# A change to a kernel

A Trainium2 kernel in Tile. Each change is traced through the code before it is run; then its result is given, and at the end why.

## The inputs

From the reference program:

~~~python
kernel_name = 'mk_conv_attn_hybrid_d2_conv_nchw128_9bfef1'
~~~

The reference program's inputs, by name, type and shape:

~~~text
x: float32 [4, 128, 64, 64]
L0_conv_seed_tok_w: float32 [8, 128]
L0_conv_seed_tok_b: float32 [8]
L0_conv_seed_detok_w: float32 [128, 8]
L0_conv_seed_detok_b: float32 [128]
L0_conv_sm_in_w: float32 [66, 8]
L0_conv_sm_in_b: float32 [66]
L0_conv_sm_conv_w: float32 [48, 3]
L0_conv_sm_conv_b: float32 [48]
L0_conv_sm_A_log: float32 [2]
L0_conv_sm_D: float32 [2]
L0_conv_sm_dt_bias: float32 [2]
L0_conv_sm_rms_w: float32 [16]
L0_conv_sm_out_w: float32 [8, 16]
L0_conv_cm_in_w: float32 [2, 196, 16]
L0_conv_cm_in_b: float32 [2, 196]
L0_conv_cm_conv_w: float32 [2, 160, 3]
L0_conv_cm_conv_b: float32 [2, 160]
L0_conv_cm_A_log: float32 [2, 4]
L0_conv_cm_D: float32 [2, 4]
L0_conv_cm_dt_bias: float32 [2, 4]
L0_conv_cm_rms_w: float32 [2, 32]
L0_conv_cm_out_w: float32 [2, 16, 32]
L0_conv_cross_W: float32 [8, 8]
L0_conv_norm1_w: float32 [128]
L0_conv_norm1_b: float32 [128]
L0_conv_norm2_w: float32 [128]
L0_conv_norm2_b: float32 [128]
L0_conv_fc1_w: float32 [256, 128]
L0_conv_fc1_b: float32 [256]
L0_conv_dw_w: float32 [256, 1, 3, 3]
L0_conv_dw_b: float32 [256]
L0_conv_fc2_w: float32 [128, 256]
L0_conv_fc2_b: float32 [128]
L0_conv_skip_scale: float32 [1]
L1_attn_Wq: float32 [128, 128]
L1_attn_bq: float32 [128]
L1_attn_Wk: float32 [128, 128]
L1_attn_bk: float32 [128]
L1_attn_Wv: float32 [128, 128]
L1_attn_bv: float32 [128]
L1_attn_gamma: float32 [128]
L1_attn_beta: float32 [128]
L1_attn_Wo: float32 [128, 128]
L1_attn_bo: float32 [128]
L1_ffn_router_w: float32 [128, 8]
L1_ffn_router_b: float32 [8]
L1_ffn_expert_w: float32 [8, 128, 128]
L1_ffn_expert_b: float32 [8, 128]
~~~

## The kernel

This version passes the check below. Parts that the changes do not touch are left out, as marked.

~~~python
from contextlib import ExitStack
from itertools import islice
import numpy as np
import concourse.bass as bass
import concourse.tile as tile
from concourse import mybir
from concourse.masks import make_identity
F32 = mybir.dt.float32
F32R = mybir.dt.float32r
U32 = mybir.dt.uint32
AF = mybir.ActivationFunctionType
ALU = mybir.AluOpType
AX = mybir.AxisListType
ENG = mybir.EngineType
PSUM = bass.MemoryType.PSUM
NBATCH, C, IMG = 4, 128, 64
L = IMG * IMG
LB = 512
NBLK = L // LB
Q = 64
NT = LB // Q
NU = NT // 2
NHEAD, HD = 4, 32
NEXP = 8
E_BUFS = 4
LNEXP = "natural_log_exp_and_others"
class Spec:
    def __init__(self, nh, n, nl, row0, rows):
        self.nh, self.n, self.nl = nh, n, nl
        self.row0, self.rows = row0, rows
        self.ng = nl // 4
        self.np = nl // 2
        self.di = nh * 8
        self.iB, self.iC, self.ix, self.iz, self.idt = 0, 384, 768, 1344, 1536
        self.nw = 1536 + 128 * self.np
SEED = Spec(nh=2, n=16, nl=4, row0=32, rows=8)
CASC = Spec(nh=4, n=64, nl=8, row0=16, rows=16)
MCOLS = ["bz", "bx", "bB", "bC", "wx0", "wx1", "wx2", "wB0", "wB1", "wB2", "wC0", "wC1",
         "wC2", "cx", "cB", "cC", "D", "rms", "bdt", "dtb", "alog"]
def pack_mamba(s, in_w, in_b, conv_w, conv_b, A_log, D, dt_bias, rms_w, out_w):
    di, n = s.di, s.n
    W = np.zeros((4, 2, 16, s.nw), np.float32)
# ... lines 43 to 47 left out
    def col(at, n):
        return slice(at, at + n)
# ... lines 50 to 67 left out
    W = W.reshape(128, -1)
    def put(name, stride, v):
        for o in range(0, 128, stride):
            cols[o:o + len(v), MCOLS.index(name)] = v
# ... lines 72 to 83 left out
def cat(parts):
    at, where, arrays = 0, {}, []
    for name, a in parts:
        a = np.asarray(a, np.float32).reshape(a.shape[0], -1)
        if a.shape[0] < 128:
            a = np.concatenate([a, np.zeros((128 - a.shape[0], a.shape[1]), np.float32)])
        where[name] = (at, at + a.shape[1])
        arrays.append(a)
        at += a.shape[1]
    return np.ascontiguousarray(np.concatenate(arrays, 1)), where
def constants():
# ... lines 95 to 104 left out
    parts = [
# ... lines 106 to 109 left out
        ("iota", np.tile(np.arange(NEXP), (128, 1))),
        ("reset", np.tile(np.arange(LB) % Q != 0, (128, 1))),
# ... lines 112 to 128 left out
    def lk(name):
        return np.asarray(a["L0_conv_" + name])
    def at(name):
        return np.asarray(a["L1_attn_" + name])
    def fk(name):
        return np.asarray(a["L1_ffn_" + name])
# ... lines 135 to 140 left out
    tok = np.zeros((128, 32), np.float32)
# ... lines 142 to 168 left out
    def __init__(self, t, where):
        self.t, self.where = t, where
    def __call__(self, name, rows=None):
        lo, hi = self.where[name]
        return self.t[:, lo:hi] if rows is None else self.t[rows, lo:hi]
class Shared:
    def __init__(self, nc, const, ident, eps, fix):
        self.nc, self.const, self.ident, self.eps = nc, const, ident, eps
        self.xp = []
        for i in range(4):
            xp = fix.tile([128, 2, 8, 48], F32, name=f"xp{i}")
            nc.gpsimd.memset(xp, 0.0)
            self.xp.append(xp)
        self.turn = 0
    def wide(self, name):
        return self.psd.tile([128, 2, LB], F32, tag="d", name=name)
def run(*gens):
    live = [[g, 0, n] for g, n in gens]
    while live:
        e = min(live, key=lambda e: (e[1] + 1) / e[2])
        try:
            next(e[0])
            e[1] += 1
        except StopIteration:
            live.remove(e)
def taps(x4, p, k):
    return x4[:, p, k:k + LB].rearrange("p (c u l) -> p c u l", c=2, l=Q)
def paired(d):
    return d.rearrange("p (u c l) -> p c u l", c=2, l=Q)
class Mamba:
    def __init__(self, sh, spec, name, w, cols, fix):
        self.sh, self.s, self.name = sh, spec, name
        nc, s = sh.nc, spec
        wc = fix.tile([128, 128 * s.ng + len(MCOLS)], F32, name="wc_" + name)
# ... lines 203 to 205 left out
        self.W = sh.wp.tile([128, 2048], F32R, tag="W", name="W_" + name)
        lo = slice(64, 128)
        for at in range(0, s.nw, LB):
            to = min(at + LB, s.nw)
            raw = sh.work.tile([128, 2, LB], F32, tag="e", bufs=E_BUFS, name="raw")[:, :, 0:to - at]
# ... lines 211 to 213 left out
            W = self.W[:, at:to]
            nc.vector.tensor_copy(W, raw[:, 0, :])
            nc.vector.tensor_sub(W[lo], raw[lo, 0, :], W[lo].bitcast(F32))
        self.bdt = fix.tile([128, 1], F32, name="bdt_" + name)
        nc.vector.tensor_add(self.bdt, self.col("bdt"), self.col("dtb"))
        self.A = fix.tile([128, 1], F32, name="A_" + name)
        nc.scalar.activation(self.A, self.col("alog"), AF.Exp)
        nc.vector.tensor_scalar(self.A, self.A, -1.0, None, ALU.mult)
        self.bias = {}
        for kind in "xBC":
            bs = fix.tile([128, 3], F32, name=f"bias{kind}_{name}")
# ... lines 225 to 229 left out
        self.halo = fix.tile([128, s.np, 2], F32, name="halo_" + name)
    def w(self, at):
        return self.W[:, at:at + 128]
    def col(self, name):
        i = MCOLS.index(name)
        return self.cols[:, i:i + 1]
    def reset(self):
        nc, s = self.sh.nc, self.s
        self.first = True
        nc.gpsimd.memset(self.halo, 0.0)
        self.last = self.sh.work.tile([128, s.np * 32], F32, tag="last_" + self.name, name="last0_" + self.name)
        nc.gpsimd.memset(self.last, 0.0)
    def silu(self, out, d, kind, first):
        nc, bs = self.sh.nc, self.bias[kind]
        nc.scalar.activation(out, d, AF.Silu, bias=bs[:, 2:3])
        if first:
            for i in range(2):
                nc.scalar.activation(out[:, :, i:i + 1], d[:, :, i:i + 1], AF.Silu, bias=bs[:, i:i + 1])
    PREP = 7
    def prep(self, it, hl):
        sh, s, nc = self.sh, self.s, self.sh.nc
        big, work, const = sh.big, sh.work, sh.const
# ... lines 252 to 255 left out
        x4 = big.tile([128, npr, LB + 2], F32R, tag="x4", name="x4")
# ... lines 257 to 273 left out
        u = work.tile([128, LB], F32, tag="u", bufs=1, name="u")
        nc.scalar.activation(u, pd, AF.Abs, bias=self.bdt)
        rl = work.tile([128, LB], F32, tag="rl", bufs=1, name="rl")
        nc.scalar.activation(rl, pd, AF.Relu, bias=self.bdt)
        yield
        nc.scalar.activation(u, u, AF.Exp, scale=-1.0)
        w1 = work.tile([128, LB], F32, tag="w1", bufs=1, name="w1")
        nc.vector.tensor_scalar(w1, u, 1.0, None, ALU.add)
        yield
        sd = work.tile([128, LB], F32, tag="sd", bufs=1, name="sd")
# ... lines 284 to 289 left out
        acs = work.tile([128, LB], F32, tag="acs", bufs=3, name="acs")
# ... lines 291 to 296 left out
        nc.scalar.activation(u, u, AF.Exp, scale=const("s_side"))
        nc.vector.tensor_mul(sd, sd, u)
        cde = work.tile([128, NT + 2], F32, tag="cde", name="cde")
# ... lines 300 to 303 left out
        cdx = work.tile([128, 16, NT + 2], F32, tag="cdx", bufs=1, name="cdx")
# ... lines 305 to 310 left out
        cds = work.tile([128, 16, NT + 2], F32, tag="cds", name="cds")
        nc.vector.tensor_copy(cds[:, 0:n, :].rearrange("p a t -> p (a t)"), pd)
        it["cds"] = cds
        pt = sh.ps("pt_sd").rearrange("s (u r) -> s u r", r=128)
# ... lines 315 to 317 left out
        for U in range(NU // 2):
            sdT = work.tile([128, ng, 8, 8], F32, tag="sdT", bufs=4, name="sdT")
# ... lines 320 to 324 left out
    FRONT = 8
    def front(self, it):
        sh, s, nc = self.sh, self.s, self.sh.nc
        big, work, const = sh.big, sh.work, sh.const
# ... lines 329 to 331 left out
        def rhs(p, k):
            return taps(x4, p, k)
        zs = big.tile([128, NU, ng, 2 * Q], F32, tag="zs", bufs=2, name="zs")
        xs = big.tile([128, NU, ng, 2 * Q], F32, tag="xs", bufs=1, name="xs")
        Bc = big.tile([128, npr, LB], F32, tag="Bc", bufs=1, name="Bc")
        Cc = big.tile([128, npr, LB], F32, tag="Cc", bufs=1, name="Cc")
        def by_tile(t):
            return t.rearrange("p u g x -> p g u x")
# ... lines 340 to 370 left out
        y = big.tile([128, NU, ng, 2 * Q], F32, tag="y", bufs=2, name="y")
        nc.scalar.activation(by_tile(y), d[:, 0:ng, :].rearrange("p g (u x) -> p g u x", u=NU), AF.Exp)
        cd = work.tile([128, 2, 16, 8, NU], F32, tag="cd", bufs=1, name="cd")
# ... lines 374 to 378 left out
        def pair(ap, u):
            return ap[:, 2 * u * Q:2 * (u + 1) * Q]
        gms, bTs, xds, xps = [], [], [], []
        for U in range(NU // 2):
# ... lines 383 to 387 left out
            bT = work.tile([128, 2, npr, 128], F32, tag="bT", name="bT")
# ... lines 389 to 396 left out
            xd = work.tile([128, ng, 8, 32], F32, tag="xd", name="xd")
# ... lines 398 to 420 left out
            gm = work.tile([128, 2, 2, 2, ng * Q], F32, tag="gm", bufs=4, name="gm")
# ... lines 422 to 428 left out
        S = sh.wide("ps_st").rearrange("p c (x u) -> p c x u", u=NU)[:, :, 0:m, :]
# ... lines 430 to 439 left out
        st = work.tile([128, 2, m, NU], F32, tag="st", bufs=1, name="st_" + self.name)
        prev = self.last
        for c in range(2):
            before = prev.rearrange("p (a d) -> p a d", d=8) if c == 0 else (
                st[:, 0, :, NU - 1].rearrange("p (a d) -> p a d", d=8))
            if c == 1 or not first:
                inj = work.tile([128, 16, 8], F32, tag="inj", bufs=1, name="inj")
# ... lines 447 to 452 left out
        self.last = work.tile([128, s.np * 32], F32, tag="last_" + self.name, name="last_" + self.name)
# ... lines 454 to 471 left out
    BACK = 13
    def back(self, it, out):
        sh, s, nc = self.sh, self.s, self.sh.nc
        work, const, ng = sh.work, sh.const, s.ng
# ... lines 476 to 479 left out
        def exponentials(u):
            U, i = divmod(u, 2)
            if i == 0:
                a3 = acs3[:, u:u + 2]
                rt = work.tile([128, 4, 2, 2, Q], F32, tag="rt", bufs=1, name="rt")
# ... lines 485 to 487 left out
                lt = work.tile([128, ng, 2, 2, Q], F32, tag="lt", bufs=1, name="lt")
# ... lines 489 to 502 left out
            for k in range(2):
                e = work.tile([128, 2, 4, ng * Q], F32, tag="e", bufs=E_BUFS, name="e")
                nc.scalar.activation(e.rearrange("s j h x -> s j (h x)"), ds[k][:, :, 0:256 * ng], AF.Exp)
                es[u].append(e)
        def within(u):
            U, i = divmod(u, 2)
            py = sh.psy.tile([128, 2, LB], F32, tag="y", name="py")
# ... lines 510 to 546 left out
        nc.scalar.activation(y, d, AF.Ln, bias=sh.eps, scale=4.0 / s.nh)
        nc.scalar.activation(y, y, AF.Exp, scale=-0.5)
# ... lines 549 to 557 left out
def rsqrt(nc, out, in_, eps):
    nc.scalar.activation(out, in_, AF.Ln, bias=eps)
    nc.scalar.activation(out, out, AF.Exp, scale=-0.5)
def layer_norm(nc, pool, ps, avg, out, x, eps, tag):
    pm = ps("ps_mean")
    nc.tensor.matmul(pm, lhsT=avg, rhs=x, start=True, stop=True)
    nc.vector.tensor_sub(out, x, pm)
    r = pool.tile([128, LB], F32, tag=tag, name="ln_r")
    nc.scalar.activation(r, out, AF.Square)
    pv = ps("ps_var")
    nc.tensor.matmul(pv, lhsT=avg, rhs=r, start=True, stop=True)
    r = pool.tile([128, LB], F32, tag=tag, name="ln_r")
    rsqrt(nc, r, pv, eps)
    nc.vector.tensor_mul(out, out, r)
    return r, pv
def group_norm(nc, const, fix, tmp, ps, x, eps):
    mean = fix.tile([128, NBATCH], F32, name="gn_mean")
    var = fix.tile([128, NBATCH], F32, name="gn_var")
    for b in range(NBATCH):
        xb = tmp.tile([128, L], F32, tag="gnx", name="gnx")
        (nc.sync if b % 2 == 0 else nc.scalar).dma_start(out=xb, in_=x[b])
        st = tmp.tile([128, NBLK, 6], F32, tag="bn", name="bn")
        for k in range(NBLK):
            nc.vector.bn_stats(st[:, k, :], xb[:, k * LB:(k + 1) * LB])
        mv = tmp.tile([128, 2], F32, tag="mv", name="mv")
# ... lines 583 to 587 left out
    shift = fix.tile([128, NBATCH], F32, name="gn_shift")
# ... lines 589 to 594 left out
    scale = fix.tile([128, NBATCH], F32, name="gn_scale")
# ... lines 596 to 598 left out
def blk(k):
    return slice(k * LB, (k + 1) * LB)
def layer0(tc, T, td, const, ident, eps, where, batches):
    nc = tc.nc
    with ExitStack() as ctx:
        fix = ctx.enter_context(tc.tile_pool(name="fix0", bufs=1))
        psw = ctx.enter_context(tc.tile_pool(name="psw", bufs=2, space=PSUM))
        dram = ctx.enter_context(tc.tile_pool(name="dram0", bufs=1, space=bass.MemoryType.DRAM))
        def ps(name):
            return psw.tile([128, LB], F32, tag="w", name=name)
        pbt = fix.tile(list(T["pb"].shape), F32, name="pb")
        nc.gpsimd.dma_start(out=pbt, in_=T["pb"])
        P = Cols(pbt, where["pb"])
        sh = Shared(nc, const, ident, eps, fix)
        with tc.tile_pool(name="gn", bufs=2) as tmp:
            lo, hi = where["const"]["grp"]
            grp = tmp.tile([128, 128], F32, name="grp")
            nc.gpsimd.dma_start(out=grp, in_=T["const"][:, lo:hi])
            scale, shift = group_norm(nc, lambda name: grp, fix, tmp, ps, T["x"], eps)
        h1 = [fix.tile([128, 10, 66], F32, name=f"h1_{i}") for i in range(2)]
        for t in h1:
            nc.gpsimd.memset(t, 0.0)
        wmix = fix.tile([128, 8, 16], F32, name="wmix")
        with tc.tile_pool(name="mixing", bufs=1) as tmp:
            ws = tmp.tile([128, 8], F32, name="ws")
            m = tmp.tile([128, 1], F32, name="ws_m")
            nc.vector.tensor_reduce(m, P("cross"), AX.X, ALU.max, negate=True)
            s = tmp.tile([128, 1], F32, name="ws_s")
# ... lines 627 to 631 left out
        bias2 = fix.tile([128, 1], F32, name="bias2")
        nc.vector.tensor_add(bias2, P("n2b"), P("detok_b"))
        work = ctx.enter_context(tc.tile_pool(name="work", bufs=2))
        big = ctx.enter_context(tc.tile_pool(name="big", bufs=2))
        sh.work, sh.big, sh.ps = work, big, ps
        sh.wp = ctx.enter_context(tc.tile_pool(name="wp", bufs=2))
        sh.psd = ctx.enter_context(tc.tile_pool(name="psd", bufs=2, space=PSUM))
        sh.psy = ctx.enter_context(tc.tile_pool(name="psy", bufs=1, space=PSUM))
        gfd = dram.tile([128, L], F32, name="gfd")
        def load(b, k):
            xin = work.tile([128, LB], F32, tag="xg", bufs=3, name="xin")
            nc.sync.dma_start(out=xin, in_=T["x"][b, :, blk(k)])
            return xin
        def normed(b, k):
            xg = load(b, k)
            nc.vector.tensor_scalar(xg, xg, scale[:, b:b + 1], shift[:, b:b + 1], ALU.mult, ALU.add)
            return xg
        def halves(x):
            hl = dram.tile([2, 128, LB], F32, tag="hl", bufs=8, name="hl")
            hi = work.tile([128, LB], F32R, tag="hi", bufs=1, name="hi")
            nc.scalar.copy(hi, x)
            lo = work.tile([128, LB], F32R, tag="lo", bufs=1, name="lo")
            nc.vector.tensor_sub(lo, x, hi.bitcast(F32))
            for i, t in enumerate((hi, lo)):
                nc.sync.dma_start(out=hl[i], in_=t.bitcast(F32))
            return hl
        mamba = {}
        def branch(name):
            if name not in mamba:
                mamba[name] = Mamba(sh, SEED if name == "seed" else CASC, name, T["w_" + name], T["c_" + name], fix)
            return mamba[name]
        class Seed:
            def __init__(self, k):
                self.k, self.i, self.last = k, None, False
            def prep(self):
# ... lines 667 to 673 left out
                    nc.tensor.matmul(pg[32 * b:32 * b + 32, :], lhsT=P("tok"), rhs=normed(b, k),
                                     start=True, stop=True)
                g = work.tile([128, LB], F32, tag="xg", bufs=3, name="g")
# ... lines 677 to 682 left out
            def done(self, po):
                gf = self.ys
                nc.vector.tensor_add(gf, po, gf)
                nc.sync.dma_start(out=gfd[:, blk(self.k)], in_=gf)
            def front(self):
                return self.m.front(self.it)
            def before(self):
                return gfd[:, blk(self.k)]
            def back(self):
                if self.i != 0:
                    self.ys = work.tile([128, LB], F32, tag="ys", name="ys")
                    nc.sync.dma_start(out=self.ys, in_=self.before())
                return self.m.back(self.it, self.done)
        sums, mids = {}, {}
        class Cascade(Seed):
            def __init__(self, b, i, k):
                self.b, self.i, self.k = b, i, k
                self.last = i == 1 and k == NBLK - 1
            def prep(self):
# ... lines 702 to 706 left out
                if i == 1:
                    if k == 0:
                        sums[b] = work.tile([128, NBLK], F32, tag="sums", name="sums")
# ... lines 710 to 718 left out
                r = work.tile([128, LB], F32, tag="sq", name="ln_r")
# ... lines 720 to 724 left out
                nc.vector.tensor_mul(xn, xn, r)
                nc.vector.tensor_scalar(xn, xn, P("n1w"), P("n1b"), ALU.mult, ALU.add)
                nc.sync.dma_start(out=td[b, :, blk(k)], in_=xn)
                yield
# ... lines 729 to 731 left out
            def before(self):
                return td[self.b, :, blk(self.k)]
            def done(self, po):
                b, k = self.b, self.k
                if self.i == 0:
                    mids[b, k] = halves(po)
                    return
                ys = self.ys
                nc.vector.scalar_tensor_tensor(ys, ys, P("skip"), po, ALU.mult, ALU.add,
                                               accum_out=sums[b][:, k:k + 1])
                nc.sync.dma_start(out=td[b, :, blk(k)], in_=ys)
        def ffn(b):
            outs, accs = {}, {}
            gmix = work.tile([128, 1], F32, tag="gmix", name="gmix")
            tot = work.tile([128, 1], F32, tag="tot", name="tot")
            nc.vector.tensor_reduce(tot, sums.pop(b), AX.X, ALU.add)
            pg = ps("ps_mix")[:, 0:1]
            nc.tensor.matmul(pg, lhsT=wmix.rearrange("p a b -> p (a b)"), rhs=tot, start=True, stop=True)
            nc.vector.tensor_scalar(gmix, pg, 1.0 / L, None, ALU.mult)
            yield
            def merge(k):
                y = work.tile([128, LB], F32, tag="outs", bufs=3, name="outs")
                outs[k] = y
                nc.sync.dma_start(out=y, in_=td[b, :, blk(k)])
                nc.vector.tensor_scalar(y, y, gmix, None, ALU.add)
                pm = ps("ps_mean")
                nc.tensor.matmul(pm, lhsT=const("avg"), rhs=y, start=True, stop=True)
                nc.vector.tensor_sub(y, y, pm)
                yield
                r = work.tile([128, LB], F32, tag="sq", name="ln_r")
# ... lines 762 to 764 left out
                gf = work.tile([128, LB], F32, tag="gf8", bufs=1, name="gf8")[0:8, :]
# ... lines 766 to 769 left out
                pd = ps("ps_det")
                nc.tensor.matmul(pd, lhsT=P("detok", slice(0, 8)), rhs=gf, start=True, stop=True)
                nc.vector.scalar_tensor_tensor(y, y, P("n2w"), pd, ALU.mult, ALU.add)
                xg = normed(b, k)
                nc.vector.scalar_tensor_tensor(y, y, bias2, xg, ALU.add, ALU.add)
                yield
            def conv(k):
                w1 = P("fc1").rearrange("p (g o) -> p g o", g=2)
                accs[k] = []
                for g in range(2):
                    h = h1[g]
                    if k == 0:
                        nc.gpsimd.memset(h[:, 0, :], 0.0)
                    if k == NBLK - 1:
                        nc.gpsimd.memset(h[:, 9, :], 0.0)
                    b1 = P("fc1_b")[:, g:g + 1]
                    ph = ps("ps_h")
                    nc.tensor.matmul(ph, lhsT=w1[:, g, :], rhs=outs[k], start=True, stop=True)
                    nc.vector.tensor_scalar(h[:, 1:9, 1:65], ph.rearrange("p (r w) -> p r w", w=IMG),
                                            b1, None, ALU.add)
                    for row, src, at in ((0, k - 1, LB - IMG), (9, k + 1, 0)):
                        if not 0 <= src < NBLK:
                            continue
                        ph = ps("ps_hh")[:, 0:IMG]
                        nc.tensor.matmul(ph, lhsT=w1[:, g, :], rhs=outs[src][:, at:at + IMG],
                                         start=True, stop=True)
                        nc.vector.tensor_scalar(h[:, row, 1:65], ph, b1, None, ALU.add)
                    acc = work.tile([128, LB], F32, tag="acc", name="acc")
                    a3 = acc.rearrange("p (r w) -> p r w", w=IMG)
                    for i in range(9):
                        tap = h[:, i // 3:i // 3 + 8, i % 3:i % 3 + IMG]
                        w = P("dw")[:, 9 * g + i:9 * g + i + 1]
                        if i == 0:
                            nc.vector.tensor_scalar(a3, tap, w, P("dw_b")[:, g:g + 1], ALU.mult, ALU.add)
                        else:
                            nc.vector.scalar_tensor_tensor(a3, tap, w, a3, ALU.mult, ALU.add)
                        if i == 4:
                            yield
                    accs[k].append(acc)
                    yield
            def close(k):
                acc = accs.pop(k)
                for a in acc:
                    nc.scalar.activation(a, a, AF.Gelu_apprx_tanh)
# ... lines 814 to 819 left out
                t = work.tile([128, LB], F32, tag="ys", name="t")
                nc.vector.scalar_tensor_tensor(t, pf, P("fc2_b"), outs[k], ALU.add, ALU.add)
                nc.gpsimd.tensor_add(t, t, xin)
                nc.sync.dma_start(out=td[b, :, blk(k)], in_=t)
                yield
            for k in range(NBLK + 2):
                if k < NBLK:
                    yield from merge(k)
                if k > 1:
                    yield from close(k - 2)
                if 0 < k <= NBLK:
                    yield from conv(k - 1)
        FFN = 1 + 8 * NBLK
        ctx.enter_context(tc.manual_schedule(engines={ENG.Activation}))
        items = [Seed(k) for k in range(NBLK)]
        every = [(b, k) for b in batches for k in range(NBLK)]
        for n in range(len(every) + 2):
            if n < len(every):
# ... lines 838 to 841 left out
        for s in range(-1, len(items) + 1):
# ... lines 843 to 847 left out
            if s + 1 < len(items):
                gens.append((items[s + 1].prep(), Mamba.PREP + 4))
            if pending is not None:
                gens.append((islice(pending, 5), 5))
# ... lines 852 to 857 left out
def layer1(tc, T, td, const, ident, eps, where, out, batches):
    nc = tc.nc
    NQT = L // 128
    LEAD = 44
    with ExitStack() as ctx:
        fix = ctx.enter_context(tc.tile_pool(name="fix1", bufs=1))
        kvp = ctx.enter_context(tc.tile_pool(name="kv", bufs=3))
        work = ctx.enter_context(tc.tile_pool(name="work1", bufs=2))
        dram = ctx.enter_context(tc.tile_pool(name="dram1", bufs=2, space=bass.MemoryType.DRAM))
        psm = ctx.enter_context(tc.tile_pool(name="psm", bufs=2, space=PSUM))
        pss = ctx.enter_context(tc.tile_pool(name="pss1", bufs=2, space=PSUM))
        psa = ctx.enter_context(tc.tile_pool(name="psa", bufs=1, space=PSUM))
        def ps(name):
            return psm.tile([128, LB], F32, tag="m", name=name)
        pct = fix.tile(list(T["pc"].shape), F32, name="pc")
        nc.scalar.dma_start(out=pct, in_=T["pc"])
        P = Cols(pct, where["pc"])
        eps6 = fix.tile([128, 1], F32, name="eps6")
        nc.gpsimd.memset(eps6, 1e-6)
        ones = fix.tile([128, 32], F32, name="ones")
        nc.gpsimd.memset(ones, 1.0)
        ones2 = fix.tile([128, 128], F32R, name="ones2")
        nc.vector.tensor_copy(ones2, const("two").to_broadcast([128, 128]))
        packs = []
        for i in range(2):
            pk = fix.tile([128, 4, 128], F32, name=f"pack{i}")
            nc.gpsimd.memset(pk, 0.0)
            packs.append(pk)
        nc.scalar.preload_act_table_set(LNEXP)
        ctx.enter_context(tc.manual_schedule(engines={ENG.PE, ENG.DVE, ENG.Pool}))
        qscale = 1.0 / float(np.sqrt(np.float32(HD)))
        qds, kds, vds, cds = {}, {}, {}, {}
        def tmp(tag, name=None, bufs=2, dtype=F32):
            return work.tile([128, LB], dtype, tag=tag, bufs=bufs, name=name or tag)
        def prepare(b, k):
            if k == 0:
                qds[b] = dram.tile([2, 128, L], F32, tag="qd", name="qd")
                kds[b] = dram.tile([2, 128, L], F32, tag="kd", name="kd")
                vds[b] = dram.tile([NHEAD, 128, NQT * HD], F32, tag="vd", name="vd")
            tk = tmp("tk")
            nc.sync.dma_start(out=tk, in_=td[b, :, blk(k)])
            yield 0.7, True
            pm = ps("ps_mean")
            nc.tensor.matmul(pm, lhsT=const("avg"), rhs=tk, start=True, stop=True)
            xl = tmp("xl")
            nc.vector.tensor_sub(xl, tk, pm)
            r = tmp("r")
            nc.scalar.activation(r, xl, AF.Square)
            yield 0.1, True
            pv = ps("ps_var")
            nc.tensor.matmul(pv, lhsT=const("avg"), rhs=r, start=True, stop=True)
            r = tmp("r")
            v = tmp("v")
            nc.scalar.activation(r, pv, AF.Ln, bias=eps)
            nc.scalar.copy(v, pv)
            nc.scalar.activation(r, r, AF.Exp, scale=-0.5)
            yield 0.7, False
            nc.vector.tensor_mul(xl, xl, r)
            f = tmp("f", "rr")
            nc.scalar.activation(f, r, AF.Square)
            yield 0.7, False
            nc.vector.tensor_mul(v, v, f)
            rsqrt(nc, v, v, eps6)
            nc.gpsimd.tensor_add(tk, tk, xl)
            nc.sync.dma_start(out=td[b, :, blk(k)], in_=tk)
            yield 1.3, False
            nc.vector.tensor_mul(v, v, xl)
            nc.vector.tensor_scalar(v, v, P("gamma"), P("beta"), ALU.mult, ALU.add)
            for name, dst in (("q", qds[b]), ("k", kds[b])):
                yield 0.75, True
                pq = ps("ps_" + name)
                nc.tensor.matmul(pq, lhsT=P("w" + name), rhs=v, start=True, stop=True)
                f = tmp("f", name + "f")
                if name == "q":
                    nc.vector.tensor_scalar(f, pq, P("bq"), qscale, ALU.add, ALU.mult)
                else:
                    nc.vector.tensor_scalar(f, pq, P("bk"), None, ALU.add)
                hi = tmp("hi", name + "h", 2, F32R)
                nc.scalar.copy(hi, f)
                yield 0.7, False
                lo = tmp("lo", name + "l", 2, F32R)
                nc.vector.tensor_sub(lo, f, hi.bitcast(F32))
                for i, src in enumerate((hi, lo)):
                    nc.sync.dma_start(out=dst[i, :, blk(k)], in_=src.bitcast(F32))
            yield 0.7, True
# ... lines 943 to 946 left out
            V = work.tile([128, NHEAD, 4, HD], F32, tag="f", name="vf")
            nc.vector.tensor_add(V, pvv.rearrange("p (i h d) -> p h i d", i=4, h=NHEAD),
                                 P("bv").rearrange("p (h d) -> p h d", h=NHEAD)[:, :, None, :].to_broadcast(
                                     [128, NHEAD, 4, HD]))
            for h in range(NHEAD):
                nc.sync.dma_start(out=vds[b][h, :, 128 * k:128 * k + 128], in_=V[:, h].rearrange("p i d -> p (i d)"))
        def tail(b, k):
            pa = work.tile([128, 2, 4, LB], F32, tag="parts", bufs=1, name="parts")
            for h in range(NHEAD):
                nc.sync.dma_start(out=pa[HD * h:HD * h + HD], in_=cds.pop((b, h, k)).rearrange("s i d l -> d s i l"))
            tk = tmp("tt", bufs=2)
            nc.sync.dma_start(out=tk, in_=td[b, :, blk(k)])
            for s in (1, 0):
                yield
                nc.gpsimd.tensor_add(pa[:, s, 0], pa[:, s, 0], pa[:, s, 1])
                yield
                nc.gpsimd.tensor_add(pa[:, s, 2], pa[:, s, 2], pa[:, s, 3])
                yield
                nc.gpsimd.tensor_add(pa[:, s, 0], pa[:, s, 0], pa[:, s, 2])
            cx = tmp("cx", bufs=1)
            for i in range(2):
                yield 1.8, False
                for tok in (slice(256 * i, 256 * i + 128), slice(256 * i + 128, 256 * i + 256)):
                    nc.vector.reciprocal(cx[:, tok], pa[:, 1, 0, tok])
            yield 0.7, False
            nc.vector.tensor_mul(cx, cx, pa[:, 0, 0])
            yield 0.75, True
            po = ps("ps_o")
            nc.tensor.matmul(po, lhsT=P("wo"), rhs=cx, start=True, stop=True)
            nc.vector.scalar_tensor_tensor(tk, po, P("bo"), tk, ALU.add, ALU.add)
            yield 0.7, True
            pm = ps("ps_mean2")
            nc.tensor.matmul(pm, lhsT=const("avg"), rhs=tk, start=True, stop=True)
            xl = tmp("xt", bufs=2)
            nc.vector.tensor_sub(xl, tk, pm)
            r = tmp("r")
            nc.scalar.activation(r, xl, AF.Square)
            yield 0.1, True
            pv = ps("ps_var2")
            nc.tensor.matmul(pv, lhsT=const("avg"), rhs=r, start=True, stop=True)
            r = tmp("r")
            rsqrt(nc, r, pv, eps)
            yield 0.7, False
            nc.vector.tensor_mul(xl, xl, r)
            yield 0.8, True
            pl = ps("ps_l")[:, 0:4 * NEXP]
            for i in range(4):
                nc.tensor.matmul(pl[:, NEXP * i:NEXP * (i + 1)], lhsT=xl[:, 128 * i:128 * i + 128],
                                 rhs=P("rw"), start=True, stop=True)
            lg = work.tile([128, 4, NEXP], F32, tag="lg", name="lg")
            nc.vector.tensor_add(lg, pl.rearrange("p (i e) -> p i e", i=4),
                                 P("rb")[:, None, :].to_broadcast([128, 4, NEXP]))
            top = work.tile([128, 4, 8], F32, tag="top", name="top")
            idx = work.tile([128, 4, 8], U32, tag="idx", name="idx")
            for i in range(4):
                nc.vector.max(top[:, i, :], lg[:, i, :])
            yield 1.2, False
            g = work.tile([128, 4, 2], F32, tag="gate", name="gate")
            nc.vector.tensor_sub(g[:, :, 1:2], top[:, :, 1:2], top[:, :, 0:1])
            nc.scalar.activation(g[:, :, 1:2], g[:, :, 1:2], AF.Exp)
            for i in range(4):
                nc.vector.max_index(idx[:, i, :], top[:, i, :], lg[:, i, :])
            yield 1.4, False
            idf = work.tile([128, 4, 8], F32, tag="idf", name="idf")
            nc.vector.tensor_copy(idf, idx)
            nc.vector.tensor_scalar(g[:, :, 0:1], g[:, :, 1:2], 1.0, None, ALU.add)
            nc.vector.reciprocal(g[:, :, 0:1], g[:, :, 0:1])
            nc.vector.tensor_mul(g[:, :, 1:2], g[:, :, 1:2], g[:, :, 0:1])
            w = work.tile([128, 2, 4, NEXP], F32, tag="w", name="w")
            iota = const("iota")[:, None, :].to_broadcast([128, 4, NEXP])
            def gate(j):
                nc.vector.tensor_tensor(w[:, j], iota, idf[:, :, j:j + 1].to_broadcast([128, 4, NEXP]),
                                        ALU.is_equal)
                nc.vector.tensor_mul(w[:, j], w[:, j], g[:, :, j:j + 1].to_broadcast([128, 4, NEXP]))
            gate(0)
            yield 1.0, False
            gate(1)
            nc.vector.tensor_add(w[:, 0], w[:, 0], w[:, 1])
            yield 0.1, True
            pw = ps("ps_w")
            for i in range(4):
                nc.tensor.transpose(pw[0:NEXP, 128 * i:128 * i + 128], w[:, 0, i, :], ident)
            wT = work.tile([NEXP, LB], F32, tag="wT", bufs=1, name="wT")
            nc.scalar.copy(wT, pw[0:NEXP, :])
            o = tmp("o")
            ew = P("ew").rearrange("p (e c) -> p e c", e=NEXP)
            sums = []
            def close():
                i, acc = sums.pop(0)
                tok = slice(128 * i, 128 * i + 128)
                pf = ps("ps_f")[:, 0:128]
                nc.tensor.matmul(pf, lhsT=P("eb", slice(0, NEXP)), rhs=wT[:, tok], start=True, stop=False)
                nc.tensor.matmul(pf, lhsT=acc, rhs=ident, start=False, stop=True)
                nc.vector.tensor_add(o[:, tok], pf, tk[:, tok])
            for i in range(4):
                tok = slice(128 * i, 128 * i + 128)
                acc = work.tile([128, 128], F32, tag="acc", name="acc")
                for e in range(0, NEXP, 2):
                    yield (1.0 if i and e == 4 else 0.7), True
                    if i and e == 4:
                        close()
                    pe = ps("ps_e")[:, 0:256]
                    nc.tensor.matmul(pe, lhsT=xl[:, tok], rhs=ew[:, e:e + 2, :].rearrange("p e c -> p (e c)"),
                                     start=True, stop=True)
                    for j in range(2):
                        we = w[:, 0, i, e + j:e + j + 1]
                        if e + j == 0:
                            nc.vector.tensor_scalar(acc, pe[:, 0:128], we, None, ALU.mult)
                        else:
                            nc.vector.scalar_tensor_tensor(acc, pe[:, 128 * j:128 * j + 128], we, acc, ALU.mult, ALU.add)
                sums.append((i, acc))
            yield 0.3, True
            close()
            nc.sync.dma_start(out=out[b, :, blk(k)], in_=o)
        units = [(b, h, k) for b in batches for k in range(NBLK) for h in range(NHEAD)]
        k4s, Vs, q4s, mxs, mrows = {}, {}, {}, {}, {}
        def load(u):
            if u >= len(units):
                return
            b, h, k = units[u]
            if h == 0 and k == 0:
                while ahead or todo:
                    if not ahead:
                        ahead.append(start(todo.pop(0)))
                    advance(ahead)
            k4 = kvp.tile([128, L], F32R, tag="k4", name="k4")
# ... lines 1073 to 1075 left out
            q4 = work.tile([128, LB], F32R, tag="q4", bufs=5, name="q4")
# ... lines 1077 to 1079 left out
            V = kvp.tile([128, NQT, HD], F32, tag="V", name="V")
            nc.sync.dma_start(out=V.rearrange("p t d -> p (t d)"), in_=vds[b][h])
            k4s[u], q4s[u], Vs[u] = k4, q4, V
        def maximum(n):
# ... lines 1084 to 1086 left out
            if i == 0:
                if u == 0:
                    load(0)
                mxs[u] = work.tile([128, 4, NBLK], F32, tag="mx", name="mx")
            if i == 16:
                load(u + 1)
            b, h, k = units[u]
            qt, kb = divmod(i, NBLK)
            p = ps("ps_mx")
            nc.tensor.matmul(p, lhsT=q4s[u][:, 128 * qt:128 * qt + 128], rhs=k4s[u][:, blk(kb)],
                             start=True, stop=True)
            nc.vector.tensor_reduce(mxs[u][:, qt, kb:kb + 1], p, AX.X, ALU.max)
        def shift(u):
            yield 0.7, False
            pk = packs[u % 2].rearrange("p q (j c) -> p q j c", c=32)
            nm = work.tile([128, 4], F32, tag="nm", name="nm")
            nc.vector.tensor_reduce(nm, mxs.pop(u), AX.X, ALU.max, negate=True)
            mh = work.tile([128, 4], F32R, tag="mh", name="mh")
            nc.vector.tensor_copy(mh, nm)
            mhf = mh.bitcast(F32)
            nc.scalar.copy(pk[:, :, :, 0], mhf[:, :, None].to_broadcast([128, 4, 4]))
            nc.vector.tensor_sub(pk[:, :, :, 1], nm[:, :, None].to_broadcast([128, 4, 4]),
                                 mhf[:, :, None].to_broadcast([128, 4, 4]))
            yield 0.1, True
            pt = ps("ps_sh")
            for qt in range(4):
                nc.tensor.transpose(pt[:, 128 * qt:128 * qt + 128], packs[u % 2][:, qt, :], ident)
            mr = work.tile([128, LB], F32R, tag="mr", bufs=3, name="mr")
            nc.scalar.copy(mr, pt)
            mrows[u] = mr
        def scores(u, g, n):
            pts = [pss.tile([128, 2, LB], F32, tag="s", name="ps_s") for _ in range(2)]
            for j in range(4):
                rows = slice(32 * j, 32 * j + 32)
                nc.tensor.matmul(pts[j // 2][:, j % 2, :], lhsT=ones2[rows, :], rhs=mrows[u][rows, :],
                                 start=True, stop=False)
            for j in range(4):
                kt = 4 * g + j
                nc.tensor.matmul(pts[j // 2][:, j % 2, :], lhsT=k4s[u][:, 128 * kt:128 * kt + 128],
                                 rhs=q4s[u], start=False, stop=True)
                if j == 1:
                    maximum(n)
            e = work.tile([128, 4, LB], F32, tag="e", bufs=3, name="e")
            for j in range(2):
                nc.scalar.activation(e[:, 2 * j:2 * j + 2], pts[j], AF.Exp)
            s2 = work.tile([128, 2, LB], F32, tag="s2", name="s2")
            nc.gpsimd.tensor_add(s2, e[:, 0:2], e[:, 2:4])
            s = tmp("es", bufs=6)
            nc.gpsimd.tensor_add(s, s2[:, 0], s2[:, 1])
            return e, s
        accs, dens = {}, {}
        def save(u, i, p):
            raw = tmp("raw", bufs=3)
            nc.scalar.copy(raw, p)
            nc.sync.dma_start(out=cds[units[u]][i].rearrange("i d l -> (i d) l"), in_=raw)
        def context(u, g, e):
            if g == 0:
                accs[u] = psa.tile([128, LB], F32, tag="acc", name="acc")
            for j in range(4):
                nc.tensor.matmul(accs[u][32 * j:32 * j + 32, :], lhsT=Vs[u][:, 4 * g + j, :], rhs=e[:, j, :],
                                 start=g == 0, stop=g == 7)
            if g == 7:
                cds[units[u]] = dram.tile([2, 4, HD, LB], F32, tag="cd", bufs=12, name="cd")
                save(u, 0, accs.pop(u))
                q4s.pop(u), mrows.pop(u), k4s.pop(u), Vs.pop(u)
        def total(u, half, sums):
            if half == 0:
                dens[u] = psa.tile([128, LB], F32, tag="den", name="den")
            for j, s in enumerate(sums):
                nc.tensor.matmul(dens[u][32 * j:32 * j + 32, :], lhsT=ones, rhs=s, start=half == 0, stop=half == 1)
            if half == 1:
                save(u, 1, dens.pop(u))
        shifts, ahead, behind, timed, soon = [], [], [], [], []
        steps = [0]
        def start(task):
            return [task, *next(task)]
        def advance(tasks):
            entry = tasks[0]
            try:
                entry[1:] = next(entry[0])
            except StopIteration:
                tasks.pop(0)
        def background(budget, due):
            pe = False
            for tasks in (shifts, ahead, behind) if steps[0] < due - 8 else (shifts, behind, ahead):
                if tasks is ahead and todo and not ahead:
                    ahead.append(start(todo.pop(0)))
                if not tasks or budget <= 0 or (pe and tasks[0][2]) or (tasks is ahead and steps[0] > due + 4):
                    continue
                budget -= tasks[0][1]
                pe = pe or (tasks[0][2] and tasks is not shifts)
                steps[0] += tasks is ahead
                advance(tasks)
            return budget
        PREP = 10 * NBLK
        todo, live = [], []
        for t in range(5 * NBLK + 5):
            if t % 5 == 0 and t < 5 * NBLK:
                live.append(prepare(batches[0], t // 5))
                next(live[-1])
            live = [p for p in live if next(p, None) is not None]
        for n in range(LEAD):
            maximum(n)
            if n == 31:
                for _ in shift(0):
                    pass
        pending, sums, full, budget = None, [], None, 0.0
        per = 8 * NHEAD * NBLK
        for G in range(8 * len(units) + 2):
            u, g = divmod(G, 8)
            n = 4 * G + LEAD
            if u < len(units):
                if G % per == 0 and G // per + 1 < len(batches):
                    steps[0] = 0
                    todo.extend(prepare(batches[G // per + 1], k) for k in range(NBLK))
                maximum(n)
                e, ss = scores(u, g, n + 1)
# ... lines 1204 to 1207 left out
            while soon and soon[0][0] <= G:
                behind.append(start(soon.pop(0)[1]))
            budget = background(min(budget + 1.3, 1.3), PREP * (G % per) / (per - 30))
            if u < len(units):
                maximum(n + 2)
            if pending is not None:
                pu, pg, pe, psum = pending
                context(pu, pg, pe)
                sums.append(psum)
            if full is not None:
                total(*full)
# ... lines 1219 to 1225 left out
            if pending is not None and pg % 4 == 3:
                full, sums = (pu, pg // 4, sums), []
            if u < len(units):
                maximum(n + 3)
                if (n + 4) % 32 == 0 and (n + 3) // 32 < len(units):
                    shifts.append(start(shift((n + 3) // 32)))
                    advance(shifts)
            pending = (u, g, e, ss) if u < len(units) else None
        for _, task in timed:
            next(task)
# ... lines 1236 to 1238 left out
def emit(tc, T, where, out, batches=range(NBATCH), layers=(0, 1), td=None):
    nc = tc.nc
    with ExitStack() as ctx:
        cp = ctx.enter_context(tc.tile_pool(name="const", bufs=1))
        ct = cp.tile(list(T["const"].shape), F32, name="const_sb")
        nc.gpsimd.dma_start(out=ct, in_=T["const"])
        const = Cols(ct, where["const"])
        ident = cp.tile([128, 128], F32, name="ident")
        make_identity(nc, ident)
        eps = cp.tile([128, 1], F32, name="eps")
        nc.gpsimd.memset(eps, 1e-5)
        if td is None:
            dram = ctx.enter_context(tc.tile_pool(name="dram", bufs=1, space=bass.MemoryType.DRAM))
            td = dram.tile([NBATCH, C, L], F32, name="td")
        if 0 in layers:
            layer0(tc, T, td, const, ident, eps, where, batches)
        if 1 in layers:
            layer1(tc, T, td, const, ident, eps, where, out, batches)
def kernel(**inputs):
    import concourse.bacc as bacc
    from concourse.bass_utils import run_bass_kernel_spmd
    nc = bacc.Bacc("TRN2", target_bir_lowering=False, num_devices=1)
    arrays, where = pack_inputs(inputs)
    T = {k: nc.dram_tensor(f"in_{k}", v.shape, F32, kind="ExternalInput").ap() for k, v in arrays.items()}
    out = nc.dram_tensor("out_0", (NBATCH, C, L), F32, kind="ExternalOutput").ap()
    with tile.TileContext(nc) as tc:
        emit(tc, T, where, out)
    r = run_bass_kernel_spmd(nc, [{f"in_{k}": v for k, v in arrays.items()}], core_ids=[0])
    return r.results[0]["out_0"].reshape(NBATCH, C, IMG, IMG)
~~~

## The check

Each version is built for the chip and then run in the instruction-level simulator with its race detector on. The run must end, and the outputs must be finite and agree with the reference within bounds. A version can fail by a data race, a semaphore race, a deadlock, NaN or inf, wrong values, a read of memory that it has not written, or a refusal by the build. The simulator fills memory that was never written with NaN and refuses most reads of bytes that still belong to an earlier tile. Tile gives a tile its slot at its first write; tiles of one tag take their slots in the order in which the code first writes them, while other ready work may be reordered; a deadlock over slots is found when the kernel is built.

## Change 1, to the kernel above

~~~diff
--- before.py
+++ after.py
@@ -864,7 +864,7 @@
         kvp = ctx.enter_context(tc.tile_pool(name="kv", bufs=3))
         work = ctx.enter_context(tc.tile_pool(name="work1", bufs=2))
         dram = ctx.enter_context(tc.tile_pool(name="dram1", bufs=2, space=bass.MemoryType.DRAM))
-        psm = ctx.enter_context(tc.tile_pool(name="psm", bufs=2, space=PSUM))
+        psm = ctx.enter_context(tc.tile_pool(name="psm", bufs=3, space=PSUM))
         pss = ctx.enter_context(tc.tile_pool(name="pss1", bufs=2, space=PSUM))
         psa = ctx.enter_context(tc.tile_pool(name="psa", bufs=1, space=PSUM))
         def ps(name):
@@ -880,8 +880,8 @@
         nc.vector.tensor_copy(ones2, const("two").to_broadcast([128, 128]))
         packs = []
         for i in range(2):
-            pk = fix.tile([128, 4, 128], F32, name=f"pack{i}")
-            nc.gpsimd.memset(pk, 0.0)
+            pk = fix.tile([128, 4, 128], F32R, name=f"pack{i}")
+            nc.gpsimd.memset(pk.bitcast(F32), 0.0)
             packs.append(pk)
         nc.scalar.preload_act_table_set(LNEXP)
         ctx.enter_context(tc.manual_schedule(engines={ENG.PE, ENG.DVE, ENG.Pool}))
@@ -911,18 +911,19 @@
             nc.scalar.activation(r, pv, AF.Ln, bias=eps)
             nc.scalar.copy(v, pv)
             nc.scalar.activation(r, r, AF.Exp, scale=-0.5)
-            yield 0.7, False
-            nc.vector.tensor_mul(xl, xl, r)
+            yield 0.4, False
+            nc.gpsimd.tensor_mul(xl, xl, r)
             f = tmp("f", "rr")
             nc.scalar.activation(f, r, AF.Square)
-            yield 0.7, False
-            nc.vector.tensor_mul(v, v, f)
+            yield 0.4, False
+            nc.gpsimd.tensor_mul(v, v, f)
             rsqrt(nc, v, v, eps6)
+            yield 0.4, False
             nc.gpsimd.tensor_add(tk, tk, xl)
             nc.sync.dma_start(out=td[b, :, blk(k)], in_=tk)
-            yield 1.3, False
-            nc.vector.tensor_mul(v, v, xl)
-            nc.vector.tensor_scalar(v, v, P("gamma"), P("beta"), ALU.mult, ALU.add)
+            yield 0.4, False
+            nc.gpsimd.tensor_mul(v, v, xl)
+            nc.scalar.activation(v, v, AF.Identity, bias=P("beta"), scale=P("gamma"))
             for name, dst in (("q", qds[b]), ("k", kds[b])):
                 yield 0.75, True
                 pq = ps("ps_" + name)
@@ -934,9 +935,9 @@
                     nc.vector.tensor_scalar(f, pq, P("bk"), None, ALU.add)
                 hi = tmp("hi", name + "h", 2, F32R)
                 nc.scalar.copy(hi, f)
-                yield 0.7, False
+                yield 0.4, False
                 lo = tmp("lo", name + "l", 2, F32R)
-                nc.vector.tensor_sub(lo, f, hi.bitcast(F32))
+                nc.gpsimd.tensor_sub(lo, f, hi.bitcast(F32))
                 for i, src in enumerate((hi, lo)):
                     nc.sync.dma_start(out=dst[i, :, blk(k)], in_=src.bitcast(F32))
             yield 0.7, True
@@ -964,12 +965,12 @@
                 yield
                 nc.gpsimd.tensor_add(pa[:, s, 0], pa[:, s, 0], pa[:, s, 2])
             cx = tmp("cx", bufs=1)
-            for i in range(2):
-                yield 1.8, False
-                for tok in (slice(256 * i, 256 * i + 128), slice(256 * i + 128, 256 * i + 256)):
-                    nc.vector.reciprocal(cx[:, tok], pa[:, 1, 0, tok])
-            yield 0.7, False
-            nc.vector.tensor_mul(cx, cx, pa[:, 0, 0])
+            yield 0.0, False
+            nc.scalar.activation(cx, pa[:, 1, 0], AF.Ln)
+            nc.scalar.activation(cx, cx, AF.Exp, scale=-1.0)
+            yield 0.4, False
+            nc.gpsimd.tensor_mul(cx, cx, pa[:, 0, 0])
+            yield 0.0, False
             yield 0.75, True
             po = ps("ps_o")
             nc.tensor.matmul(po, lhsT=P("wo"), rhs=cx, start=True, stop=True)
@@ -986,8 +987,9 @@
             nc.tensor.matmul(pv, lhsT=const("avg"), rhs=r, start=True, stop=True)
             r = tmp("r")
             rsqrt(nc, r, pv, eps)
-            yield 0.7, False
-            nc.vector.tensor_mul(xl, xl, r)
+            yield 0.4, False
+            nc.gpsimd.tensor_mul(xl, xl, r)
+            yield 0.0, False
             yield 0.8, True
             pl = ps("ps_l")[:, 0:4 * NEXP]
             for i in range(4):
@@ -1006,22 +1008,22 @@
             nc.scalar.activation(g[:, :, 1:2], g[:, :, 1:2], AF.Exp)
             for i in range(4):
                 nc.vector.max_index(idx[:, i, :], top[:, i, :], lg[:, i, :])
-            yield 1.4, False
+            yield 0.6, False
             idf = work.tile([128, 4, 8], F32, tag="idf", name="idf")
-            nc.vector.tensor_copy(idf, idx)
+            nc.gpsimd.tensor_copy(idf, idx)
             nc.vector.tensor_scalar(g[:, :, 0:1], g[:, :, 1:2], 1.0, None, ALU.add)
             nc.vector.reciprocal(g[:, :, 0:1], g[:, :, 0:1])
-            nc.vector.tensor_mul(g[:, :, 1:2], g[:, :, 1:2], g[:, :, 0:1])
+            nc.gpsimd.tensor_mul(g[:, :, 1:2], g[:, :, 1:2], g[:, :, 0:1])
             w = work.tile([128, 2, 4, NEXP], F32, tag="w", name="w")
             iota = const("iota")[:, None, :].to_broadcast([128, 4, NEXP])
             def gate(j):
                 nc.vector.tensor_tensor(w[:, j], iota, idf[:, :, j:j + 1].to_broadcast([128, 4, NEXP]),
                                         ALU.is_equal)
-                nc.vector.tensor_mul(w[:, j], w[:, j], g[:, :, j:j + 1].to_broadcast([128, 4, NEXP]))
+                nc.gpsimd.tensor_mul(w[:, j], w[:, j], g[:, :, j:j + 1].to_broadcast([128, 4, NEXP]))
             gate(0)
-            yield 1.0, False
+            yield 0.4, False
             gate(1)
-            nc.vector.tensor_add(w[:, 0], w[:, 0], w[:, 1])
+            nc.gpsimd.tensor_add(w[:, 0], w[:, 0], w[:, 1])
             yield 0.1, True
             pw = ps("ps_w")
             for i in range(4):
@@ -1097,20 +1099,20 @@
                              start=True, stop=True)
             nc.vector.tensor_reduce(mxs[u][:, qt, kb:kb + 1], p, AX.X, ALU.max)
         def shift(u):
-            yield 0.7, False
+            yield 0.5, False
             pk = packs[u % 2].rearrange("p q (j c) -> p q j c", c=32)
+            mx = mxs.pop(u)
             nm = work.tile([128, 4], F32, tag="nm", name="nm")
-            nc.vector.tensor_reduce(nm, mxs.pop(u), AX.X, ALU.max, negate=True)
-            mh = work.tile([128, 4], F32R, tag="mh", name="mh")
-            nc.vector.tensor_copy(mh, nm)
-            mhf = mh.bitcast(F32)
-            nc.scalar.copy(pk[:, :, :, 0], mhf[:, :, None].to_broadcast([128, 4, 4]))
-            nc.vector.tensor_sub(pk[:, :, :, 1], nm[:, :, None].to_broadcast([128, 4, 4]),
-                                 mhf[:, :, None].to_broadcast([128, 4, 4]))
+            nc.vector.tensor_reduce(nm, mx, AX.X, ALU.max, negate=True)
+            nc.vector.tensor_reduce(pk[:, :, :, 0], mx[:, :, None, :].to_broadcast([128, 4, 4, NBLK]), AX.X, ALU.max,
+                                    negate=True)
+            nc.gpsimd.tensor_sub(pk[:, :, :, 1].bitcast(F32), nm[:, :, None].to_broadcast([128, 4, 4]),
+                                 pk[:, :, :, 0].bitcast(F32))
+            yield 0.0, False
             yield 0.1, True
             pt = ps("ps_sh")
             for qt in range(4):
-                nc.tensor.transpose(pt[:, 128 * qt:128 * qt + 128], packs[u % 2][:, qt, :], ident)
+                nc.tensor.transpose(pt[:, 128 * qt:128 * qt + 128], packs[u % 2][:, qt, :].bitcast(F32), ident)
             mr = work.tile([128, LB], F32R, tag="mr", bufs=3, name="mr")
             nc.scalar.copy(mr, pt)
             mrows[u] = mr
@@ -1135,9 +1137,7 @@
             nc.gpsimd.tensor_add(s, s2[:, 0], s2[:, 1])
             return e, s
         accs, dens = {}, {}
-        def save(u, i, p):
-            raw = tmp("raw", bufs=3)
-            nc.scalar.copy(raw, p)
+        def save(u, i, raw):
             nc.sync.dma_start(out=cds[units[u]][i].rearrange("i d l -> (i d) l"), in_=raw)
         def context(u, g, e):
             if g == 0:
@@ -1147,15 +1147,21 @@
                                  start=g == 0, stop=g == 7)
             if g == 7:
                 cds[units[u]] = dram.tile([2, 4, HD, LB], F32, tag="cd", bufs=12, name="cd")
-                save(u, 0, accs.pop(u))
+                raw = tmp("raw")
+                nc.scalar.copy(raw, accs.pop(u))
+                save(u, 0, raw)
                 q4s.pop(u), mrows.pop(u), k4s.pop(u), Vs.pop(u)
         def total(u, half, sums):
+            p = ps("ps_den")
+            for j, s in enumerate(sums):
+                nc.tensor.matmul(p[32 * j:32 * j + 32, :], lhsT=ones, rhs=s, start=True, stop=True)
             if half == 0:
-                dens[u] = psa.tile([128, LB], F32, tag="den", name="den")
-            for j, s in enumerate(sums):
-                nc.tensor.matmul(dens[u][32 * j:32 * j + 32, :], lhsT=ones, rhs=s, start=half == 0, stop=half == 1)
-            if half == 1:
-                save(u, 1, dens.pop(u))
+                dens[u] = tmp("den", bufs=1)
+                nc.scalar.copy(dens[u], p)
+            else:
+                raw = tmp("raw")
+                nc.vector.tensor_add(raw, p, dens.pop(u))
+                save(u, 1, raw)
         shifts, ahead, behind, timed, soon = [], [], [], [], []
         steps = [0]
         def start(task):
@@ -1178,7 +1184,7 @@
                 steps[0] += tasks is ahead
                 advance(tasks)
             return budget
-        PREP = 10 * NBLK
+        PREP = 11 * NBLK
         todo, live = [], []
         for t in range(5 * NBLK + 5):
             if t % 5 == 0 and t < 5 * NBLK:
~~~

### Trace

1. Hunks in order.
 - `psm` goes from `bufs=2` to `bufs=3`.
 - `packs` become F32R, with the memset through `bitcast(F32)`.
 - `prepare`: several multiplies and the `lo` subtraction move from `nc.vector` to `nc.gpsimd`; gamma/beta becomes an `Identity` activation; costs change, and one new `yield 0.4, False` stands before `nc.gpsimd.tensor_add(tk, tk, xl)`.
 - `tail`: the reciprocal becomes Ln then Exp(-1), some ops go to Pool, and yields change.
 - `shift`: `mh` is dropped; a reduce writes `pk[:, :, :, 0]`, and Pool writes column 1.
 - `save`, `context`, `total`: `raw` has 2 slots; the `den` PSUM tile becomes `ps("ps_den")` plus an SBUF tag `den` with 1 slot.
 - `PREP` goes from `10 * NBLK` to `11 * NBLK`.

2. PSUM room. A `psm` tile is 512 × 4 = 2048 bytes, one bank. A `pss` tile is `[128, 2, 512]`, two banks. Before: 2 + 2·2 + 2 (`acc`, `den`) = 8. After: 3 + 4 + 1 = 8. The eight banks stated by the Trainium skill's PSUM page are filled exactly, so this fits.

3. SBUF growth. `raw` loses one 2 KiB slot, `den` adds one 2 KiB slot, and `mh` disappears. There is no net growth.

4. New Pool operands. In `prepare` these are `xl, r`, `v, f`, `v, xl`, `f, hi`: all `work` tiles in SBUF. `pv` is first copied by `nc.scalar.copy(v, pv)`. In `tail` they are `cx, pa`, `xl, r`, `idf, idx`, `g`, `w`. In `shift` they are `nm` and `pk`. None is PSUM, which GpSimd cannot reach. The `raw` add reads one PSUM input (`p`) and one SBUF input on VectorE, within the limit of one PSUM tensor.

5. `total`. Does `start=True` on each half lose sums? Half 0 receives four `s` tiles (pg 0..3), j = 0..3, and writes rows 0-31, 32-63, 64-95, 96-127. Each matmul has its own quadrant, so no zero region overlaps another. The result is copied to `dens[u]`. Half 1 writes another PSUM tile, and `tensor_add(raw, p, dens.pop(u))` adds the two. The arithmetic is kept. The single `den` slot of u+1 is first written after the half-1 add of u in code order. No wait cycle appears here.

6. `shift`. `mx[:, :, None, :]` broadcast to `[128,4,4,8]` and reduced over X gives `[128,4,4]`, matching `pk[:, :, :, 0]`. A maximum written as F32R is the rounded value; `nm` minus it is the remainder. Columns 2..31 stay zero from the memset. The transposes read F32 views against an F32 `ident`. The values agree with the former `mh` path. Whether the builder comments on an F32R maximum output is not shown; no sum is accumulated there.

7. `tail` advancement. The first six yields are bare, and the first tuple yield is still after them, so `start` still unpacks a pair. `cx` is now Exp(-Ln(den)). den is a sum of exponentials of scores shifted by their maximum, so it is positive. Extra 0.0 yields only add steps. This closes for values.

8. `prepare` yield count. Old: 0.7, 0.1, 0.7, 0.7, 1.3 (five), then two per q and k (four), then the final `yield 0.7, True`: ten. New: 0.7, 0.1, 0.4, 0.4, 0.4, 0.4 (six), four for q and k, one final: eleven. `PREP = 11 * NBLK` agrees. A generator with eleven yields needs twelve `next` calls to run its last section.

9. Who else counts these steps? The prologue: `for t in range(5 * NBLK + 5)`, an unchanged context line, with NBLK = 4096/512 = 8, so t = 0..44. On `t % 5 == 0`, `live.append(prepare(batches[0], t // 5))` and `next(live[-1])`; then every tick, `live = [p for p in live if next(p, None) is not None]`.
 - First trip, k = 0: started at t = 0, one call plus one in the same tick. Twelve calls are reached at t = 10. It completes.
 - Middle trip, k = 4: started at t = 20, twelfth call at t = 30. It completes.
 - k = 6: started at t = 30, twelfth call at t = 40. It completes.
 - Last trip, k = 7: started at t = 35, with call 2 at t = 35, call 3 at t = 36, and call 11 at t = 44. The loop ends there.
 In the old version call 11 was exactly the one that ran the tail past yield ten. Now call 11 stops at yield eleven.

10. What is lost? The code after the last `yield 0.7, True`: the V projection (partly left out) and `nc.sync.dma_start(out=vds[b][h, :, 128 * k:128 * k + 128], ...)` for k = 7, h = 0..3. So columns 896..1023 of each `vds[batches[0]][h]` receive no write. The q and k stores for k = 7 were issued before that yield, so they are complete.

11. Can something finish the leftover generator? After the loop `live` is not used in any printed line. `load` drains only `ahead` and `todo`, and `todo` is filled only with `batches[G // per + 1]`. `background` uses `shifts, ahead, behind`. Lines 1204 to 1207 and 1219 to 1225 are left out, but unit 0's load comes earlier: `maximum(0)` in the LEAD loop calls `load(0)` when i == 0 and u == 0. Even a later completion would follow that read in code order.

12. The read. `load(0)` issues `nc.sync.dma_start(out=V.rearrange("p t d -> p (t d)"), in_=vds[b][h])`, all NQT·HD = 32·32 = 1024 columns. Columns 896..1023 were never written under that tile. `context` at g = 7 uses `Vs[u][:, 4 * g + j, :]` for tiles 28..31, exactly those columns. If the read itself were let through, NaN would reach `accs`.

13. Later batches go through `ahead` until StopIteration, so they are complete; the fault is in the first batch only.

14. Weighing. Banks, Pool operands, the `den` split and the `shift` rewrite close in steps 2 to 7. The certain fault is the prologue: one yield was added, the background count was updated, and the prologue's 45 ticks were not. It holds on every schedule, since the write is never emitted. The forecast is failure through a read of unwritten DRAM by the V load of batch 0; NaN in the context is the downstream form of the same fault.

Verdict before the run: it reads memory that it has not written, or goes out of bounds (chance of passing: 4 in 100).

### Result

The version produced NaN or inf.

~~~text
NonfiniteError: vd_48669 has 16384 nan elements, 12.5%
~~~

## Trying a fix

Steps 9 to 12 found this. The message's vd tile has 16384 nan elements: 128 partitions × 128 columns, 896..1023, hence 12.5% of one head's 128 × 1024 elements. The repair must give the k = 7 generator its twelfth call; no other printed prologue needs this.

~~~diff
--- before.py
+++ after.py
@@ -1187,5 +1187,5 @@
         PREP = 11 * NBLK
         todo, live = [], []
-        for t in range(5 * NBLK + 5):
+        for t in range(5 * NBLK + 6):
             if t % 5 == 0 and t < 5 * NBLK:
                 live.append(prepare(batches[0], t // 5))
~~~

With 46 ticks, the k = 7 generator receives its twelfth call at t = 45 and issues all four V stores before `load(0)`. The guard `t < 5 * NBLK` prevents another start, and only this generator is live then, so slot pressure does not rise. The remaining risk is a fault hidden behind the early stop: Pool ordering, the F32R packs, the new `den` tiles, or left-out lines around `timed`. These look sound in the printed code. Chance of passing: 90 in 100.

The patched version passed the check.

The run confirms that the 46th tick, t = 45, is enough for the check; the patched version was not run on a chip. The patch cures the fault: the missing stores are issued, and nothing of the change is given up. The message's 16384 elements and 12.5% fit one head's slice, such as the one that `load(0)` reads, and not the whole `vd` tile: that tile has four heads, each of which lacked these columns, so 65536 elements in all were unwritten. Draining `live` after the loop, before `for n in range(LEAD)`, would mend it too (not run). The pass covers the other hunks together and proves none of them alone.

## Why change 1 failed

The deciding rule comes from the code: a generator with n yields needs n + 1 calls of `next` to run its last section. Before the change, ten yields and a last trip that got eleven calls matched exactly, so the tick count of the prologue protected the V stores with no call to spare. A chip would be harmed too: V for the last 512 keys of the first batch would be leftover DRAM bytes (not run).

The trace in hindsight. Steps 8 to 10 decided it, and their count holds. The trace's forecast put the unwritten read first and NaN in the context downstream; the message reports the NaN already at `vd`, so the cause and the place hold and only the way of reporting differs.

Step 7, on how `start` meets the bare yields of `tail`, rests on left-out lines, and step 6 leaves open whether the builder objects to the F32R maximum. The build reached simulation, and the patched version keeps both and passes, which settles these for the check only. Step 11 could not see two left-out passages; the result shows that they did not finish the generator before the load.

To carry over. When a yield is added to a generator, recount every loop that advances it by a fixed number of ticks, and trace the last generator started to its final section. Updating one counter, here `PREP`, does not cover the prologue.
